# A change to a kernel

A Trainium2 kernel in raw Bass. Each change is traced through the code before it is run; then its result is given, and at the end why.

## The inputs

From the reference program:

~~~python
kernel_name = 'mk_conv_seq_d2_conv_nchw64_r4_80fe60'
~~~

The reference program's inputs, by name, type and shape:

~~~text
x: float32 [16, 16, 64, 64]
L0_conv_filt: float32 [16, 1, 9, 9]
L1_conv_weights: float32 [2304, 1]
~~~

## The kernel

This version passes the check below.

~~~python
import concourse.bass as bass
from concourse import mybir
from contextlib import ExitStack
def blur_binary_conv(nc, x, filt, weights, out):
    f32, i32, f8 = mybir.dt.float32, mybir.dt.int32, mybir.dt.float8e4
    ALU, ACT, AX = mybir.AluOpType, mybir.ActivationFunctionType, mybir.AxisListType
    B, C, H, W = x.shape
    K1 = filt.shape[2]
    K2 = 3
    CO = out.shape[1]
    PAD1 = K1 // 2
    S = 8
    NT = H // S
    NI = NT + 1
    SR, RQ = 2, 4
    GROUPS = C // 4
    PAIRS = C // 2
    HALVES = 2
    TH = NT // HALVES
    N = TH * NT * B
    STEPS = HALVES * GROUPS
    ROWS1 = 2 * S + S - 1
    ROW0 = S - 1
    PITCH = ROWS1 * S * 2
    TABLE = S * PITCH
    SLOTS = S + 2
    RUN = N // 4
    SLOT = 2 * S * RUN
    PAIR = SLOTS * SLOT
    R2, Q2 = 4, 2
    WINDOWS = 4
    GB = 4
    KINDS = 3
    MAIN, FROM_ABOVE, FROM_BELOW = range(KINDS)
    WLEN = KINDS * WINDOWS * 128
    RING, Y_RING = 4, 3
    KL = 4
    WARM_UP = 34
    COQ = 4
    table = nc.dram_tensor("filter_table", (C * TABLE,), f32)
    sign_words = nc.dram_tensor("sign_words", (HALVES * PAIRS * PAIR,), f32)
    weight_words = nc.dram_tensor("weight_words", (C * R2 * Q2 * WLEN // 4,), f32)
    ctx = ExitStack()
    with ctx:
        def sb(name, shape, dt):
            return ctx.enter_context(nc.sbuf_tensor(name, shape, dt))
        def sem(name):
            return ctx.enter_context(nc.semaphore(name))
        filt_pad = sb("filt_pad", [C, K1, 3 * S], f32)
        table_sb = sb("table_sb", [C, S, K1, S, 2], f32)
        w_in = sb("w_in", [C, CO, K2, K2], f32)
        w_out = sb("w_out", [128, C * K2 * K2], f32)
        w_abs = sb("w_abs", [128, C * K2 * K2], f32)
        w_sum = sb("w_sum", [128, 1], f32)
        scale = sb("scale", [128, 1], f32)
        w_rows = sb("w_rows", [C, R2, Q2, KINDS, WINDOWS, 128], f8)
        w_band = sb("w_band", [128, KINDS, WINDOWS, 128], f8)
        zeros = sb("zeros", [HALVES * PAIRS, SLOT], f32)
        x_raw = sb("x_raw", [128, GROUPS, NI, RQ, W], f32)
        x_edge = sb("x_edge", [128, GROUPS, 2, NI, RQ, S], f32)
        x_t = sb("x_t", [128, GROUPS, NI, NI, 32], f32)
        bands = sb("bands", [128, 2 * GROUPS, 2, 64, 2], f32)
        idle_sign = sb("idle_sign", [C, 1], f32)
        idle = sb("idle", [128, N], mybir.dt.bfloat16)
        ones_raw = sb("ones_raw", [128, 2, RQ, S], f32)
        ones_cols = sb("ones_cols", [128, 2, 32], f32)
        ones_t = sb("ones_t", [128, NI, NI], f32)
        flip_cols = sb("flip_cols", [128, NT * NT], i32)
        flip = sb("flip", [128, HALVES, TH * NT, B // 4], i32)
        sg = sb("sg", [128, HALVES, PAIRS, N], f8)
        taps = sb("taps", [128, HALVES, GB, 4, N], f8)
        y_cols = sb("y_cols", [128, Y_RING, N], f32)
        y_sb = sb("y_sb", [128, HALVES, CO // COQ, 2, S, W], f32)
        ps_a = [[ctx.enter_context(nc.psum_tensor(f"ps_a{a}{i}", [128, N], f32)) for i in range(2)]
                for a in range(2)]
        ps_b = [ctx.enter_context(nc.psum_tensor(f"ps_b{i}", [128, N], f32)) for i in range(RING)]
        filt_pad_zeroed, filt_loaded, w_loaded = sem("filt_pad_zeroed"), sem("filt_loaded"), sem("w_loaded")
        table_zeroed, table_filled, table_stored = sem("table_zeroed"), sem("table_filled"), sem("table_stored")
        pads_zeroed, edges_zeroed, edges_ready = sem("pads_zeroed"), sem("edges_zeroed"), sem("edges_ready")
        x_pool_loaded = sem("x_pool_loaded")
        x_loaded = [sem(f"x_loaded{G}") for G in range(GROUPS)]
        bands_loaded = [sem(f"bands_loaded{G}") for G in range(GROUPS)]
        tiles_ready = sem("tiles_ready")
        ones_set, ones_cut, ones_turned, ones_filled, ones_ready = (
            sem("ones_set"), sem("ones_cut"), sem("ones_turned"), sem("ones_filled"), sem("ones_ready"))
        idle_zeroed, sign_table_loaded = sem("idle_zeroed"), sem("sign_table_loaded")
        norm_done, flip_cols_ready, flip_ready = sem("norm_done"), sem("flip_cols_ready"), sem("flip_ready")
        abs_ready, sum_ready, scale_ready = sem("abs_ready"), sem("sum_ready"), sem("scale_ready")
        w_rows_zeroed, w_signs_placed, w_rows_ready = (
            sem("w_rows_zeroed"), sem("w_signs_placed"), sem("w_rows_ready"))
        w_rows_stored, w_band_loaded = sem("w_rows_stored"), sem("w_band_loaded")
        zeros_ready, slots_zeroed = sem("zeros_ready"), sem("slots_zeroed")
        sums_done, signs_taken, signs_ready = sem("sums_done"), sem("signs_taken"), sem("signs_ready")
        signs_stored = [sem(f"signs_stored{s}") for s in range(STEPS)]
        taps_pool_loaded = [sem(f"taps_pool_loaded{h}") for h in range(HALVES)]
        taps_loaded = [sem(f"taps_loaded{h}") for h in range(HALVES)]
        y_summed, y_scaled, y_turned = sem("y_summed"), sem("y_scaled"), sem("y_turned")
        sp_stored, act_stored, pool_stored = sem("sp_stored"), sem("act_stored"), sem("pool_stored")
        block = ctx.enter_context(nc.Block())
        def group(h, g):
            return [(h, g, j) for j in range(2)]
        SEAM = group(0, 0) + group(0, 1) + group(0, 2)
        LATE = group(0, 3) + [b for g in range(GB) for b in group(1, g)]
        BANKS = SEAM + LATE
        ORDER = [(0, 0), (1, 0), (0, 1), (0, 2), (1, 1), (0, 3), (1, 2), (1, 3)]
        def step(h, G):
            return ORDER.index((h, G))
        def load_x(eng, G, a, sr, u, done=None):
            p = 64 * a + 32 * sr
            first = 1 if sr == 0 else 0
            eng.dma_start(x_raw[p + u:p + 32:2, G, first:first + NT].rearrange("i t r w -> i t (r w)"),
                          bass.AP(x.tensor, ((4 * G + 2 * a + u) * H + RQ * (1 - sr)) * W,
                                  [[C * H * W, B], [S * W, NT], [1, RQ * W]])
                          ).then_inc(x_loaded[G] if done is None else done, 16)
        def filter_columns(odd, d):
            return (table_sb[:, :, :, KL * odd:KL * odd + KL, d],
                    bass.AP(filt_pad, S - 1 + S * d - 2 * (KL - 1) - odd,
                            [[K1 * 3 * S, C], [1, S], [3 * S, K1], [2, KL]]))
        def load_bands(eng, G, halves=range(2)):
            eng.wait_ge(table_zeroed, 16)
            eng.wait_ge(table_stored, 16)
            for u in range(2):
                for a in halves:
                    eng.dma_start(bands[64 * a:64 * a + 64, 2 * G + u].rearrange("k r m d -> k (r m d)"),
                                  bass.AP(table, (4 * G + 2 * a + u) * TABLE,
                                          [[2 * S, S], [PITCH, S], [1, 256]])).then_inc(bands_loaded[G], 16)
        X_PARTS = [(a, sr, u) for a in range(2) for sr in range(2) for u in range(2)]
        FIRST = 5
        def wait_x(eng, G):
            if G == 0:
                eng.wait_ge(x_pool_loaded, 16 * (8 - FIRST))
            eng.wait_ge(x_loaded[G], 16 * (8 if G else FIRST))
        def store_signs(eng, h, G, a):
            for u in range(2):
                eng.dma_start(bass.AP(sign_words, (h * PAIRS + 2 * G + a) * PAIR + SLOT + u * S * RUN,
                                      [[SLOT, S], [RUN, S], [1, RUN]]),
                              sg[64 * u:64 * u + 64, h, 2 * G + a].bitcast(f32)
                              ).then_inc(signs_stored[step(h, G)], 16)
        def load_taps(eng, h, G):
            eng.wait_ge(signs_stored[step(h, G)], 16 * 4)
            for a in range(2):
                p = 16 * (2 * G + a)
                eng.dma_start(taps[p:p + 16, h].rearrange("k g j n -> k g (j n)").bitcast(f32),
                              bass.AP(sign_words, (h * PAIRS + 2 * G + a) * PAIR,
                                      [[4 * RUN, 16], [2 * SLOT, GB], [1, 4 * RUN]])
                              ).then_inc((taps_pool_loaded if step(h, G) < STEPS - 2 else taps_loaded)[h], 16)
        STAGES = [(h, gp) for h in range(HALVES) for gp in range(2)]
        QUARTERS = [(q, tb) for q in range(COQ) for tb in range(2)]
        def store_stage(eng, h, gp, share, done):
            last = max(BANKS.index(b) for b in group(h, 2 * gp) + group(h, 2 * gp + 1))
            eng.wait_ge(y_turned, 2 * (last + 1))
            for q, tb in share:
                for tq in range(2):
                    t = TH * h + 2 * tb + tq
                    eng.dma_start(
                        bass.AP(out.tensor, (q * (CO // COQ) * H + t * S + 4 * gp) * W,
                                [[CO * H * W, B], [H * W, CO // COQ], [1, 4 * W]]),
                        y_sb[32 * q + tb:32 * q + 32:2, h, :, tq, 4 * gp:4 * gp + 4].rearrange(
                            "i c r w -> i c (r w)")).then_inc(done, 16)
        @block.sync
        def _(sp):
            sp.wait_ge(filt_pad_zeroed, 1)
            sp.dma_start(filt_pad[:, :, S - 1:S - 1 + K1], filt.rearrange("c a h w -> (c a) h w")
                         ).then_inc(filt_loaded, 16)
            for part in X_PARTS[:FIRST]:
                load_x(sp, 0, *part)
            load_bands(sp, 0, (0,))
            for part in X_PARTS[:4]:
                load_x(sp, 1, *part)
            load_bands(sp, 1, (0,))
            for part in X_PARTS[:4]:
                load_x(sp, 2, *part)
            for part in X_PARTS:
                load_x(sp, 3, *part)
            for s, (h, G) in enumerate(ORDER):
                sp.wait_ge(signs_ready, s + 1)
                store_signs(sp, h, G, 0)
            load_taps(sp, *ORDER[-1])
            for h, gp in STAGES[:-1]:
                store_stage(sp, h, gp, QUARTERS[:4], sp_stored)
            store_stage(sp, *STAGES[-1], QUARTERS[:3], sp_stored)
            sp.wait_ge(sp_stored, 16 * (3 * 8 + 6))
        @block.gpsimd
        def _(pool):
            for part in X_PARTS[FIRST:]:
                load_x(pool, 0, *part, x_pool_loaded)
            def pads(groups, n):
                nc.gpsimd.memset(x_edge[:, groups].rearrange("p g e t r q -> p (g e t r q)"), 0.0
                                 ).then_inc(edges_zeroed, 1)
                pool.wait_ge(edges_zeroed, n)
                for a in range(2):
                    p = 64 * a
                    nc.gpsimd.memset(x_raw[p:p + 32, groups, 0].rearrange("p g r w -> p g (r w)"), 0.0
                                     ).then_inc(pads_zeroed, 1)
                    nc.gpsimd.memset(x_raw[p + 32:p + 64, groups, NT].rearrange("p g r w -> p g (r w)"), 0.0
                                     ).then_inc(pads_zeroed, 1)
            def edges(G):
                wait_x(pool, G)
                pool.wait_ge(pads_zeroed, 8 if G else 4)
                nc.gpsimd.tensor_copy(x_edge[:, G, 0, :, :, PAD1:].rearrange("p t r q -> p (t r) q"),
                                      x_raw[:, G, :, :, 0:PAD1].rearrange("p t r q -> p (t r) q")
                                      ).then_inc(edges_ready, 1)
                nc.gpsimd.tensor_copy(x_edge[:, G, 1, :, :, 0:PAD1].rearrange("p t r q -> p (t r) q"),
                                      x_raw[:, G, :, :, W - PAD1:].rearrange("p t r q -> p (t r) q")
                                      ).then_inc(edges_ready, 1)
            pads(slice(0, 1), 1)
            edges(0)
            pool.dma_start(w_in[:, :, :, :].rearrange("c o y x -> c o (y x)"),
                           bass.AP(weights.tensor, 0, [[K2 * K2, C], [C * K2 * K2, CO], [1, K2 * K2]])
                           ).then_inc(w_loaded, 16)
            pool.dma_start(w_out[:, :],
                           bass.AP(weights.tensor, 0, [[C * K2 * K2, CO], [0, 128 // CO], [1, C * K2 * K2]])
                           ).then_inc(w_loaded, 16)
            pads(slice(1, GROUPS), 2)
            nc.gpsimd.memset(zeros[:, :], 0.0).then_inc(zeros_ready, 1)
            nc.gpsimd.memset(w_rows[:, :, :, :, :, :].rearrange("c r q k w m -> c (r q k w m)").bitcast(f32), 0.0
                             ).then_inc(w_rows_zeroed, 1)
            edges(1)
            load_bands(pool, 2)
            pool.wait_ge(zeros_ready, 1)
            for slot in (0, SLOTS - 1):
                pool.dma_start(bass.AP(sign_words, slot * SLOT, [[PAIR, HALVES * PAIRS], [1, SLOT]]),
                               zeros[:, :]).then_inc(slots_zeroed, 16)
            edges(2)
            load_bands(pool, 3)
            pool.wait_ge(slots_zeroed, 32)
            load_taps(pool, *ORDER[0])
            edges(3)
            load_taps(pool, *ORDER[1])
            pool.wait_ge(w_signs_placed, 16)
            for kind, to, of in ((FROM_ABOVE, 1, 3), (FROM_BELOW, 2, 0)):
                nc.gpsimd.tensor_copy(w_rows[:, to, :, kind].rearrange("c q w m -> c q (w m)"),
                                      w_rows[:, of, :, MAIN].rearrange("c q w m -> c q (w m)")
                                      ).then_inc(w_rows_ready, 1)
            pool.wait_ge(w_rows_ready, 2)
            for u in range(2):
                pool.dma_start(bass.AP(weight_words, u * Q2 * WLEN // 4,
                                       [[R2 * 2 * Q2 * WLEN // 4, PAIRS], [2 * Q2 * WLEN // 4, R2],
                                        [1, Q2 * WLEN // 4]]),
                               w_rows[u::2].rearrange("c r q k w m -> c r (q k w m)").bitcast(f32)
                               ).then_inc(w_rows_stored, 16)
            pool.wait_ge(w_rows_stored, 32)
            pool.dma_start(w_band[:, :, :, :].rearrange("p k w m -> p (k w m)").bitcast(f32),
                           bass.AP(weight_words, 0, [[WLEN // 4, 128], [1, WLEN // 4]])
                           ).then_inc(w_band_loaded, 16)
            for s in range(2, STEPS - 2):
                load_taps(pool, *ORDER[s])
            for h, gp in STAGES[:-1]:
                store_stage(pool, h, gp, QUARTERS[4:], pool_stored)
            store_stage(pool, *STAGES[-1], QUARTERS[3:6], pool_stored)
            pool.wait_ge(pool_stored, 16 * (3 * 8 + 6))
        @block.vector
        def _(dve):
            nc.vector.memset(filt_pad[:, :, :], 0.0).then_inc(filt_pad_zeroed, 1)
            nc.vector.memset(idle[:, :].bitcast(f32), 0.0).then_inc(idle_zeroed, 1)
            dve.wait_ge(filt_loaded, 16)
            for d in range(2):
                nc.vector.tensor_copy(*filter_columns(0, d)).then_inc(table_filled, 1)
            def turn(G, rows=slice(0, NI)):
                wait_x(dve, G)
                dve.wait_ge(pads_zeroed, 8 if G else 4)
                nc.vector.transpose(x_t[:, G, 1:NT, rows],
                                    x_raw[:, G, rows, :, PAD1:W - PAD1].rearrange("p t r (j q) -> p j (t r) q", q=S)
                                    ).then_inc(tiles_ready, 1)
                dve.wait_ge(edges_ready, 2 * G + 2)
                for e in range(2):
                    nc.vector.transpose(x_t[:, G, e * NT, rows],
                                        x_edge[:, G, e, rows].rearrange("p t r q -> p t (r q)")
                                        ).then_inc(tiles_ready, 1)
            def ones():
                nc.vector.memset(ones_raw[:, :, :, :], 1.0).then_inc(ones_set, 1)
                dve.wait_ge(ones_set, 1)
                nc.vector.memset(ones_raw[:, 0, :, 0:PAD1], 0.0).then_inc(ones_cut, 1)
                nc.vector.memset(ones_raw[:, 1, :, PAD1:], 0.0).then_inc(ones_cut, 1)
                dve.wait_ge(ones_cut, 2)
                nc.vector.transpose(ones_cols[:, :, :], ones_raw[:, :, :, :].rearrange("p e r q -> p e (r q)")
                                    ).then_inc(ones_turned, 1)
                nc.vector.memset(ones_t[:, :, :], 1.0).then_inc(ones_turned, 1)
                dve.wait_ge(ones_turned, 2)
                for e in range(2):
                    nc.vector.tensor_copy(ones_t[:, e * NT], ones_cols[:, e, 0:NI]).then_inc(ones_filled, 1)
                dve.wait_ge(ones_filled, 2)
                nc.vector.memset(ones_t[0:32, :, 0], 0.0).then_inc(ones_ready, 1)
                nc.vector.memset(ones_t[32:64, :, NT], 0.0).then_inc(ones_ready, 1)
            def flips():
                dve.wait_ge(norm_done, 1)
                nc.vector.tensor_scalar(flip_cols[:, :], ps_b[0][:, 0:NT * NT], 0.0, -2139062144.0,
                                        ALU.is_lt, ALU.mult).then_inc(flip_cols_ready, 1)
                dve.wait_ge(flip_cols_ready, 1)
                nc.vector.tensor_copy(flip[:, :, :, :].rearrange("p h t w -> p (h t) w"),
                                      flip_cols[:, :, None].to_broadcast([128, NT * NT, B // 4])
                                      ).then_inc(flip_ready, 1)
                dve.wait_ge(flip_ready, 1)
            def weight_scales():
                dve.wait_ge(w_loaded, 32)
                nc.vector.scalar_tensor_tensor(out=w_abs[:, :], in0=w_out[:, :], scalar=-1.0,
                                               in1=w_out[:, :], op0=ALU.mult, op1=ALU.max
                                               ).then_inc(abs_ready, 1)
                dve.wait_ge(abs_ready, 1)
                nc.vector.reduce_sum(w_sum[:, :], w_abs[:, :], axis=AX.X).then_inc(sum_ready, 1)
                dve.wait_ge(sum_ready, 1)
                nc.vector.tensor_scalar(scale[:, :], w_sum[:, :], 1.0 / (C * K2 * K2), None, ALU.mult
                                        ).then_inc(scale_ready, 1)
            def divide(s):
                h, G = ORDER[s]
                dve.wait_ge(signs_taken, 2 * s + 2)
                pair = sg[:, h, 2 * G:2 * G + 2].bitcast(i32)
                nc.vector.tensor_tensor(
                    pair, pair,
                    flip[:, h].rearrange("p t w -> p (t w)")[:, None, :].to_broadcast([128, 2, N // 4]),
                    ALU.bitwise_xor).then_inc(signs_ready, 1)
            def turn_back(b, h, g, j):
                dve.wait_ge(y_scaled, b + 1)
                for tq in range(2):
                    nc.vector.transpose(
                        y_sb[:, h, :, tq, 2 * g:2 * g + 2].rearrange("p c r (t j k) -> p t c r j k", j=2, k=4)[
                            :, :, :, :, j],
                        y_cols[:, b % Y_RING].rearrange("p (b q t i) -> p q t i b", b=2, q=2, t=NT)[:, tq]
                    ).then_inc(y_turned, 1)
            turn(0, slice(0, TH + 1))
            ones()
            turn(0, slice(TH + 1, NI))
            turn(1)
            flips()
            divide(0)
            divide(1)
            turn(2)
            divide(2)
            turn(3)
            divide(3)
            weight_scales()
            for s in range(4, STEPS):
                divide(s)
            for b, bank in enumerate(BANKS):
                turn_back(b, *bank)
        @block.scalar
        def _(act_e):
            act_e.wait_ge(idle_zeroed, 1)
            act_e.dma_start(bass.AP(table, 0, [[PITCH, C * S], [PITCH - ROW0 * 2 * S, 2], [1, ROW0 * 2 * S]]),
                            idle[:, 0:2 * 2 * ROW0 * 2 * S].bitcast(f32).rearrange("p (e n) -> p e n", e=2)
                            ).then_inc(table_zeroed, 16)
            nc.scalar.activation(idle_sign[:, :], idle[0:C, 0:1], ACT.Sign).then_inc(sign_table_loaded, 1)
            act_e.wait_ge(filt_loaded, 16)
            for d in range(2):
                to, of = filter_columns(1, d)
                nc.scalar.activation(to, of, ACT.Copy).then_inc(table_filled, 1)
            act_e.wait_ge(table_filled, 4)
            act_e.dma_start(bass.AP(table, ROW0 * 2 * S, [[TABLE, C], [PITCH, S], [1, K1 * 2 * S]]),
                            table_sb[:, :, :, :, :].rearrange("c q r k d -> c q (r k d)")).then_inc(table_stored, 16)
            load_bands(act_e, 0, (1,))
            for part in X_PARTS[4:]:
                load_x(act_e, 1, *part)
            load_bands(act_e, 1, (1,))
            for part in X_PARTS[4:]:
                load_x(act_e, 2, *part)
            def place_weight_signs():
                act_e.wait_ge(w_loaded, 32)
                act_e.wait_ge(w_rows_zeroed, 1)
                for rho in range(2):
                    for kappa in range(4):
                        for first in range(2):
                            s = first + kappa + 1
                            taps_x = slice(0, K2, 2) if first == 0 else slice(1, 2)
                            nw = 2 - first
                            rows = w_rows[:, :, s % 2, MAIN, s // 2:s // 2 + nw, 4 * rho + kappa::8]
                            r0 = R2 - 1 - rho
                            nc.scalar.activation(
                                rows[:, r0 - K2 + 1:r0 + 1].rearrange("c r w o -> c w r o"),
                                w_in[:, :, ::-1, taps_x].rearrange("c o y x -> c x y o"),
                                ACT.Sign, saturate=False).then_inc(w_signs_placed, 1)
            def take_signs(s):
                h, G = ORDER[s]
                for a in range(2):
                    act_e.wait_ge(sums_done, 2 * s + a + 1)
                    nc.scalar.activation(sg[:, h, 2 * G + a], ps_a[a][s % 2][:, :], ACT.Sign, saturate=False
                                         ).then_inc(signs_taken, 1)
            def send_signs(s):
                act_e.wait_ge(signs_ready, s + 1)
                store_signs(act_e, *ORDER[s], 1)
            def scale_sums(b):
                act_e.wait_ge(y_summed, b + 1)
                if b >= Y_RING:
                    act_e.wait_ge(y_turned, 2 * (b - Y_RING + 1))
                nc.scalar.activation(y_cols[:, b % Y_RING], ps_b[b % RING][:, :], ACT.Copy, scale=scale[:, 0:1]
                                     ).then_inc(y_scaled, 1)
            for s in range(STEPS):
                take_signs(s)
                send_signs(s)
                if s == 0:
                    place_weight_signs()
            load_taps(act_e, *ORDER[-2])
            act_e.wait_ge(scale_ready, 1)
            for b in range(len(BANKS)):
                scale_sums(b)
            store_stage(act_e, *STAGES[-1], QUARTERS[6:], act_stored)
            act_e.wait_ge(act_stored, 16 * 4)
        @block.tensor
        def _(pe):
            def blur(s):
                h, G = ORDER[s]
                if h == 0:
                    pe.wait_ge(bands_loaded[G], 16 * 4)
                    pe.wait_ge(tiles_ready, 3 * G + 6 if G else 3)
                elif G == 0:
                    pe.wait_ge(tiles_ready, 6)
                if s >= 2:
                    pe.wait_ge(signs_taken, 2 * (s - 2) + 2)
                shifts = [(dr, dc) for dr in range(2) for dc in range(2)]
                for i, (dr, dc) in enumerate(shifts):
                    for a in range(2):
                        rows = slice(64 * a, 64 * a + 64)
                        for u in range(2):
                            last = nc.tensor.matmul(
                                ps_a[a][s % 2][64 * u:64 * u + 64, :],
                                bands[rows, 2 * G + u, dr, :, dc],
                                x_t[rows, G, dc:dc + NT, TH * h + dr:TH * h + dr + TH, u::2].rearrange(
                                    "p j t i -> p t j i"),
                                start=(i == 0), stop=(i == len(shifts) - 1))
                        if i == len(shifts) - 1:
                            last.then_inc(sums_done, 1)
            def norm():
                pe.wait_ge(ones_ready, 2)
                for i, (dr, dc) in enumerate([(dr, dc) for dr in range(2) for dc in range(2)]):
                    for u in range(2):
                        last = nc.tensor.matmul(
                            ps_b[0][64 * u:64 * u + 64, 0:NT * NT], bands[0:64, 0, dr, :, dc],
                            ones_t[0:64, dc:dc + NT, dr:dr + NT].rearrange("p j t -> p t j"),
                            start=(i == 0), stop=(i == 3))
                last.then_inc(norm_done, 1)
            def window(j, w):
                col = 2 * j - 1 + w
                if col < 0:
                    return col % 4, slice(1, NT), slice(0, NT - 1)
                if col > 3:
                    return col % 4, slice(0, NT - 1), slice(1, NT)
                return col, slice(0, NT), slice(0, NT)
            def bank_sums(b, h, g, j):
                if b >= RING:
                    pe.wait_ge(y_scaled, b - RING + 1)
                elif b == 0:
                    pe.wait_ge(flip_ready, 1)
                bank = ps_b[b % RING][:, :].rearrange("m (t j i) -> m t j i", t=TH, j=NT)
                more = []
                if g == 0:
                    more.append((FROM_ABOVE, h, GB - 1, slice(1, TH), slice(0, TH - 1)))
                    if h == 1:
                        more.append((FROM_ABOVE, 0, GB - 1, slice(0, 1), slice(TH - 1, TH)))
                if g == GB - 1:
                    more.append((FROM_BELOW, h, 0, slice(0, TH - 1), slice(1, TH)))
                    if h == 0:
                        more.append((FROM_BELOW, 1, 0, slice(TH - 1, TH), slice(0, 1)))
                order = (1, 2, 0, 3)
                for w in order:
                    col, o, r = window(j, w)
                    last = nc.tensor.matmul(
                        bank[:, :, o], w_band[:, MAIN, w],
                        taps[:, h, GB - 1 - g, KL - 1 - col].rearrange("k (t j i) -> k t j i", t=TH, j=NT)[:, :, r],
                        start=(w == order[0]), stop=(w == order[-1] and not more), skip_group_check=True)
                for kind, h2, g2, to, of in more:
                    for w in order:
                        col, o, r = window(j, w)
                        last = nc.tensor.matmul(
                            bank[:, to, o], w_band[:, kind, w],
                            taps[:, h2, GB - 1 - g2, KL - 1 - col].rearrange("k (t j i) -> k t j i", t=TH, j=NT)[:, of, r],
                            start=False, stop=(w == order[-1] and to == more[-1][3]), skip_group_check=True)
                last.then_inc(y_summed, 1)
            def warm_up():
                pe.wait_ge(idle_zeroed, 1)
                for _ in range(WARM_UP):
                    nc.tensor.matmul(ps_b[RING - 1][:, :], idle[:, 0:128], idle[:, :], start=True, stop=True)
            warm_up()
            blur(0)
            norm()
            for s in range(1, STEPS):
                blur(s)
            pe.wait_ge(w_band_loaded, 16)
            pe.wait_ge(taps_pool_loaded[0], 16 * PAIRS)
            for b, bank in enumerate(SEAM):
                bank_sums(b, *bank)
            pe.wait_ge(taps_pool_loaded[1], 16 * (PAIRS - 4))
            pe.wait_ge(taps_loaded[1], 16 * 4)
            for b, bank in enumerate(LATE):
                bank_sums(len(SEAM) + b, *bank)
_INS = ["x", "L0_conv_filt", "L1_conv_weights"]
def kernel(**inputs):
    import numpy as _np
    import concourse.bacc as _bacc
    from concourse import mybir as _mybir
    from concourse.bass_utils import run_bass_kernel_spmd as _run
    nc = _bacc.Bacc("TRN2", target_bir_lowering=False, num_devices=1)
    arrays, args = {}, []
    for name in _INS:
        a = _np.ascontiguousarray(inputs[name])
        arrays[f"in_{name}_dram"] = a
        args.append(nc.dram_tensor(f"in_{name}_dram", a.shape, _mybir.dt.from_np(a.dtype), kind="ExternalInput").ap())
    dt = _mybir.dt.from_np(_np.dtype("float32"))
    args.append(nc.dram_tensor("out_0_dram", inputs["x"].shape, dt, kind="ExternalOutput").ap())
    blur_binary_conv(nc, *args)
    r = _run(nc, [arrays], core_ids=[0])
    return r.results[0]["out_0_dram"]
~~~

## The check

Each version is built for the chip and then run in the instruction-level simulator with its race detector on. The run must end, and the outputs must be finite and agree with the reference within bounds. A version can fail by a data race, a semaphore race, a deadlock, NaN or inf, wrong values, a read of memory that it has not written, or a refusal by the build. The simulator fills memory that was never written with NaN and refuses most reads of bytes that still belong to an earlier tile. The race detector takes semaphore waits and drains, with what follows from them, as order. Queue order serves between TensorE's matmuls and transposes, except in the row-tile case below; on another engine it does not order a compute instruction's write after an earlier compute instruction's read, whatever the distance. It also counts as data races, when nothing orders them, two engines on one PSUM bank and 32-partition quadrant, reads included; two matmuls from different row tiles of one tiling mode into one bank and quadrant; and two Pool instructions in which different Q7 cores both read or both write the same 16 partitions, the cores being counted from each operand's start partition. A wait on an engine's compute instruction covers its earlier compute instructions. Most reads of SBUF or PSUM bytes last written under another tensor's name are refused, padding included.

## Change 1, to the kernel above

~~~diff
--- before.py
+++ after.py
@@ -46,6 +46,7 @@
             return ctx.enter_context(nc.sbuf_tensor(name, shape, dt))
         def sem(name):
             return ctx.enter_context(nc.semaphore(name))
+        filt_sb = sb("filt_sb", [C, K1, K1], f32)
         filt_pad = sb("filt_pad", [C, K1, 3 * S], f32)
         table_sb = sb("table_sb", [C, S, K1, S, 2], f32)
         w_in = sb("w_in", [C, CO, K2, K2], f32)
@@ -74,11 +75,11 @@
         ps_a = [[ctx.enter_context(nc.psum_tensor(f"ps_a{a}{i}", [128, N], f32)) for i in range(2)]
                 for a in range(2)]
         ps_b = [ctx.enter_context(nc.psum_tensor(f"ps_b{i}", [128, N], f32)) for i in range(RING)]
-        filt_pad_zeroed, filt_loaded, w_loaded = sem("filt_pad_zeroed"), sem("filt_loaded"), sem("w_loaded")
+        filt_pad_zeroed, filt_padded, filt_loaded, w_loaded = sem("filt_pad_zeroed"), sem("filt_padded"), sem("filt_loaded"), sem("w_loaded")
         table_zeroed, table_filled, table_stored = sem("table_zeroed"), sem("table_filled"), sem("table_stored")
         pads_zeroed, edges_zeroed, edges_ready = sem("pads_zeroed"), sem("edges_zeroed"), sem("edges_ready")
-        x_pool_loaded = sem("x_pool_loaded")
         x_loaded = [sem(f"x_loaded{G}") for G in range(GROUPS)]
+        first_bands_loaded = sem("first_bands_loaded")
         bands_loaded = [sem(f"bands_loaded{G}") for G in range(GROUPS)]
         tiles_ready = sem("tiles_ready")
         ones_set, ones_cut, ones_turned, ones_filled, ones_ready = (
@@ -105,31 +106,26 @@
         ORDER = [(0, 0), (1, 0), (0, 1), (0, 2), (1, 1), (0, 3), (1, 2), (1, 3)]
         def step(h, G):
             return ORDER.index((h, G))
-        def load_x(eng, G, a, sr, u, done=None):
+        def load_x(eng, G, a, sr, u):
             p = 64 * a + 32 * sr
             first = 1 if sr == 0 else 0
             eng.dma_start(x_raw[p + u:p + 32:2, G, first:first + NT].rearrange("i t r w -> i t (r w)"),
                           bass.AP(x.tensor, ((4 * G + 2 * a + u) * H + RQ * (1 - sr)) * W,
                                   [[C * H * W, B], [S * W, NT], [1, RQ * W]])
-                          ).then_inc(x_loaded[G] if done is None else done, 16)
+                          ).then_inc(x_loaded[G], 16)
         def filter_columns(odd, d):
             return (table_sb[:, :, :, KL * odd:KL * odd + KL, d],
                     bass.AP(filt_pad, S - 1 + S * d - 2 * (KL - 1) - odd,
                             [[K1 * 3 * S, C], [1, S], [3 * S, K1], [2, KL]]))
-        def load_bands(eng, G, halves=range(2)):
+        def load_bands(eng, G, halves=range(2), done=None):
             eng.wait_ge(table_zeroed, 16)
             eng.wait_ge(table_stored, 16)
             for u in range(2):
                 for a in halves:
                     eng.dma_start(bands[64 * a:64 * a + 64, 2 * G + u].rearrange("k r m d -> k (r m d)"),
                                   bass.AP(table, (4 * G + 2 * a + u) * TABLE,
-                                          [[2 * S, S], [PITCH, S], [1, 256]])).then_inc(bands_loaded[G], 16)
-        X_PARTS = [(a, sr, u) for a in range(2) for sr in range(2) for u in range(2)]
-        FIRST = 5
-        def wait_x(eng, G):
-            if G == 0:
-                eng.wait_ge(x_pool_loaded, 16 * (8 - FIRST))
-            eng.wait_ge(x_loaded[G], 16 * (8 if G else FIRST))
+                                          [[2 * S, S], [PITCH, S], [1, 256]])
+                                  ).then_inc(bands_loaded[G] if done is None else done, 16)
         def store_signs(eng, h, G, a):
             for u in range(2):
                 eng.dma_start(bass.AP(sign_words, (h * PAIRS + 2 * G + a) * PAIR + SLOT + u * S * RUN,
@@ -159,31 +155,28 @@
                             "i c r w -> i c (r w)")).then_inc(done, 16)
         @block.sync
         def _(sp):
-            sp.wait_ge(filt_pad_zeroed, 1)
-            sp.dma_start(filt_pad[:, :, S - 1:S - 1 + K1], filt.rearrange("c a h w -> (c a) h w")
-                         ).then_inc(filt_loaded, 16)
-            for part in X_PARTS[:FIRST]:
-                load_x(sp, 0, *part)
-            load_bands(sp, 0, (0,))
-            for part in X_PARTS[:4]:
-                load_x(sp, 1, *part)
-            load_bands(sp, 1, (0,))
-            for part in X_PARTS[:4]:
-                load_x(sp, 2, *part)
-            for part in X_PARTS:
-                load_x(sp, 3, *part)
+            sp.dma_start(filt_sb[:, :, :], filt.rearrange("c a h w -> (c a) h w")).then_inc(filt_loaded, 16)
+            for G in range(GROUPS):
+                for a in range(2):
+                    for sr in range(2):
+                        for u in range(2):
+                            load_x(sp, G, a, sr, u)
             for s, (h, G) in enumerate(ORDER):
                 sp.wait_ge(signs_ready, s + 1)
                 store_signs(sp, h, G, 0)
             load_taps(sp, *ORDER[-1])
             for h, gp in STAGES[:-1]:
-                store_stage(sp, h, gp, QUARTERS[:4], sp_stored)
+                store_stage(sp, h, gp, QUARTERS[:3], sp_stored)
             store_stage(sp, *STAGES[-1], QUARTERS[:3], sp_stored)
-            sp.wait_ge(sp_stored, 16 * (3 * 8 + 6))
+            sp.wait_ge(sp_stored, 16 * (3 * 6 + 6))
         @block.gpsimd
         def _(pool):
-            for part in X_PARTS[FIRST:]:
-                load_x(pool, 0, *part, x_pool_loaded)
+            pool.dma_start(w_in[:, :, :, :].rearrange("c o y x -> c o (y x)"),
+                           bass.AP(weights.tensor, 0, [[K2 * K2, C], [C * K2 * K2, CO], [1, K2 * K2]])
+                           ).then_inc(w_loaded, 16)
+            pool.dma_start(w_out[:, :],
+                           bass.AP(weights.tensor, 0, [[C * K2 * K2, CO], [0, 128 // CO], [1, C * K2 * K2]])
+                           ).then_inc(w_loaded, 16)
             def pads(groups, n):
                 nc.gpsimd.memset(x_edge[:, groups].rearrange("p g e t r q -> p (g e t r q)"), 0.0
                                  ).then_inc(edges_zeroed, 1)
@@ -195,7 +188,7 @@
                     nc.gpsimd.memset(x_raw[p + 32:p + 64, groups, NT].rearrange("p g r w -> p g (r w)"), 0.0
                                      ).then_inc(pads_zeroed, 1)
             def edges(G):
-                wait_x(pool, G)
+                pool.wait_ge(x_loaded[G], 16 * 8)
                 pool.wait_ge(pads_zeroed, 8 if G else 4)
                 nc.gpsimd.tensor_copy(x_edge[:, G, 0, :, :, PAD1:].rearrange("p t r q -> p (t r) q"),
                                       x_raw[:, G, :, :, 0:PAD1].rearrange("p t r q -> p (t r) q")
@@ -204,29 +197,19 @@
                                       x_raw[:, G, :, :, W - PAD1:].rearrange("p t r q -> p (t r) q")
                                       ).then_inc(edges_ready, 1)
             pads(slice(0, 1), 1)
+            pool.wait_ge(pads_zeroed, 4)
+            pads(slice(1, GROUPS), 2)
+            pool.wait_ge(pads_zeroed, 8)
+            nc.gpsimd.memset(zeros[:, :], 0.0).then_inc(zeros_ready, 1)
+            load_bands(pool, 0, (0,))
             edges(0)
-            pool.dma_start(w_in[:, :, :, :].rearrange("c o y x -> c o (y x)"),
-                           bass.AP(weights.tensor, 0, [[K2 * K2, C], [C * K2 * K2, CO], [1, K2 * K2]])
-                           ).then_inc(w_loaded, 16)
-            pool.dma_start(w_out[:, :],
-                           bass.AP(weights.tensor, 0, [[C * K2 * K2, CO], [0, 128 // CO], [1, C * K2 * K2]])
-                           ).then_inc(w_loaded, 16)
-            pads(slice(1, GROUPS), 2)
-            nc.gpsimd.memset(zeros[:, :], 0.0).then_inc(zeros_ready, 1)
-            nc.gpsimd.memset(w_rows[:, :, :, :, :, :].rearrange("c r q k w m -> c (r q k w m)").bitcast(f32), 0.0
-                             ).then_inc(w_rows_zeroed, 1)
-            edges(1)
-            load_bands(pool, 2)
+            load_bands(pool, 1)
             pool.wait_ge(zeros_ready, 1)
             for slot in (0, SLOTS - 1):
                 pool.dma_start(bass.AP(sign_words, slot * SLOT, [[PAIR, HALVES * PAIRS], [1, SLOT]]),
                                zeros[:, :]).then_inc(slots_zeroed, 16)
-            edges(2)
-            load_bands(pool, 3)
-            pool.wait_ge(slots_zeroed, 32)
-            load_taps(pool, *ORDER[0])
-            edges(3)
-            load_taps(pool, *ORDER[1])
+            edges(1)
+            load_bands(pool, 2)
             pool.wait_ge(w_signs_placed, 16)
             for kind, to, of in ((FROM_ABOVE, 1, 3), (FROM_BELOW, 2, 0)):
                 nc.gpsimd.tensor_copy(w_rows[:, to, :, kind].rearrange("c q w m -> c q (w m)"),
@@ -239,25 +222,33 @@
                                         [1, Q2 * WLEN // 4]]),
                                w_rows[u::2].rearrange("c r q k w m -> c r (q k w m)").bitcast(f32)
                                ).then_inc(w_rows_stored, 16)
+            edges(2)
+            load_bands(pool, 3)
             pool.wait_ge(w_rows_stored, 32)
             pool.dma_start(w_band[:, :, :, :].rearrange("p k w m -> p (k w m)").bitcast(f32),
                            bass.AP(weight_words, 0, [[WLEN // 4, 128], [1, WLEN // 4]])
                            ).then_inc(w_band_loaded, 16)
-            for s in range(2, STEPS - 2):
+            pool.wait_ge(slots_zeroed, 32)
+            load_taps(pool, *ORDER[0])
+            edges(3)
+            for s in range(1, STEPS - 2):
                 load_taps(pool, *ORDER[s])
             for h, gp in STAGES[:-1]:
-                store_stage(pool, h, gp, QUARTERS[4:], pool_stored)
+                store_stage(pool, h, gp, QUARTERS[3:], pool_stored)
             store_stage(pool, *STAGES[-1], QUARTERS[3:6], pool_stored)
-            pool.wait_ge(pool_stored, 16 * (3 * 8 + 6))
+            pool.wait_ge(pool_stored, 16 * (3 * 10 + 6))
         @block.vector
         def _(dve):
             nc.vector.memset(filt_pad[:, :, :], 0.0).then_inc(filt_pad_zeroed, 1)
             nc.vector.memset(idle[:, :].bitcast(f32), 0.0).then_inc(idle_zeroed, 1)
+            dve.wait_ge(filt_pad_zeroed, 1)
             dve.wait_ge(filt_loaded, 16)
+            nc.vector.tensor_copy(filt_pad[:, :, S - 1:S - 1 + K1], filt_sb[:, :, :]).then_inc(filt_padded, 1)
+            dve.wait_ge(filt_padded, 1)
             for d in range(2):
                 nc.vector.tensor_copy(*filter_columns(0, d)).then_inc(table_filled, 1)
             def turn(G, rows=slice(0, NI)):
-                wait_x(dve, G)
+                dve.wait_ge(x_loaded[G], 16 * 8)
                 dve.wait_ge(pads_zeroed, 8 if G else 4)
                 nc.vector.transpose(x_t[:, G, 1:NT, rows],
                                     x_raw[:, G, rows, :, PAD1:W - PAD1].rearrange("p t r (j q) -> p j (t r) q", q=S)
@@ -317,8 +308,10 @@
                             :, :, :, :, j],
                         y_cols[:, b % Y_RING].rearrange("p (b q t i) -> p q t i b", b=2, q=2, t=NT)[:, tq]
                     ).then_inc(y_turned, 1)
+            ones()
+            nc.vector.memset(w_rows[:, :, :, :, :, :].rearrange("c r q k w m -> c (r q k w m)").bitcast(f32), 0.0
+                             ).then_inc(w_rows_zeroed, 1)
             turn(0, slice(0, TH + 1))
-            ones()
             turn(0, slice(TH + 1, NI))
             turn(1)
             flips()
@@ -340,19 +333,14 @@
                             idle[:, 0:2 * 2 * ROW0 * 2 * S].bitcast(f32).rearrange("p (e n) -> p e n", e=2)
                             ).then_inc(table_zeroed, 16)
             nc.scalar.activation(idle_sign[:, :], idle[0:C, 0:1], ACT.Sign).then_inc(sign_table_loaded, 1)
-            act_e.wait_ge(filt_loaded, 16)
+            act_e.wait_ge(filt_padded, 1)
             for d in range(2):
                 to, of = filter_columns(1, d)
                 nc.scalar.activation(to, of, ACT.Copy).then_inc(table_filled, 1)
             act_e.wait_ge(table_filled, 4)
             act_e.dma_start(bass.AP(table, ROW0 * 2 * S, [[TABLE, C], [PITCH, S], [1, K1 * 2 * S]]),
                             table_sb[:, :, :, :, :].rearrange("c q r k d -> c q (r k d)")).then_inc(table_stored, 16)
-            load_bands(act_e, 0, (1,))
-            for part in X_PARTS[4:]:
-                load_x(act_e, 1, *part)
-            load_bands(act_e, 1, (1,))
-            for part in X_PARTS[4:]:
-                load_x(act_e, 2, *part)
+            load_bands(act_e, 0, (1,), first_bands_loaded)
             def place_weight_signs():
                 act_e.wait_ge(w_loaded, 32)
                 act_e.wait_ge(w_rows_zeroed, 1)
@@ -383,11 +371,10 @@
                     act_e.wait_ge(y_turned, 2 * (b - Y_RING + 1))
                 nc.scalar.activation(y_cols[:, b % Y_RING], ps_b[b % RING][:, :], ACT.Copy, scale=scale[:, 0:1]
                                      ).then_inc(y_scaled, 1)
+            place_weight_signs()
             for s in range(STEPS):
                 take_signs(s)
                 send_signs(s)
-                if s == 0:
-                    place_weight_signs()
             load_taps(act_e, *ORDER[-2])
             act_e.wait_ge(scale_ready, 1)
             for b in range(len(BANKS)):
@@ -399,7 +386,9 @@
             def blur(s):
                 h, G = ORDER[s]
                 if h == 0:
-                    pe.wait_ge(bands_loaded[G], 16 * 4)
+                    if G == 0:
+                        pe.wait_ge(first_bands_loaded, 16 * 2)
+                    pe.wait_ge(bands_loaded[G], 16 * (4 if G else 2))
                     pe.wait_ge(tiles_ready, 3 * G + 6 if G else 3)
                 elif G == 0:
                     pe.wait_ge(tiles_ready, 6)
~~~

### Trace

1. Hunks in order.
   - New SBUF `filt_sb` [C, K1, K1].
   - Semaphores: `filt_padded` and `first_bands_loaded` added, `x_pool_loaded` removed.
   - `load_x` always increments `x_loaded[G]`. `load_bands` gains `done`. `X_PARTS`, `FIRST` and `wait_x` go.
   - SP: the filter goes to `filt_sb`, SP issues all x loads and no bands; store share `[:3]`.
   - Pool: weight DMAs first, both `pads` calls early, half of bands 0 and all of bands 1 to 3, `w_rows` memset removed, `edges` and `load_taps` reordered, share `[3:]`.
   - DVE: filter copy added, `ones()` earlier, `w_rows` memset added.
   - ACT: waits on `filt_padded`; `load_bands(act_e, 0, (1,), first_bands_loaded)`; no x loads; `place_weight_signs()` before the step loop.
   - PE: a second wait for G = 0.

2. Sizes. `x_raw[p + u:p + 32:2]` has 16 partitions, so B = 16. A 512-column bank fits N = TH·NT·B with NT = 8 and TH = 4. W = 64 and PAD1 = 4 fit seven columns of tiles, and K1 is 9. `ORDER` implies GROUPS = 4, so C = 16 and PAIRS = 8. `filt_sb` adds 324 bytes per partition. The large tensors (x_t 41472, x_raw 36864, y_sb 32768, taps 16384, w_rows 12288, and the rest) come to about 192 KB against about 213 KB usable, so there is room.

3. Is every name still defined? `wait_x` was called in `edges` and `turn`; both now say `wait_ge(x_loaded[G], 16 * 8)`. `X_PARTS` was used on SP, Pool and ACT, and all those loops are replaced. No stale name remains.

4. x loads. SP runs 2·2·2 = 8 DMAs for each G, giving 128 on `x_loaded[G]`. Waiters ask for 128, the full count, so partial DMA counts cannot satisfy the wait. Destinations are rows 1..8 on sr = 0 partitions and 0..7 on sr = 1; the pad memsets take row 0 and row NT = 8. They are disjoint.

5. Filter path. Could the copy into `filt_pad` outrun its memset? DVE waits `filt_pad_zeroed` 1 and `filt_loaded` 16, then copies into columns 7..15 of 24, then waits `filt_padded` 1. Its own `filter_columns(0, d)` follow that wait. ACT waits `filt_padded` 1, which carries both the memset and the copy. Operands are [16, 9, 9] fp32 in SBUF on both sides, starting at partition 0: legal. ACT and DVE write separate halves of `table_sb`, and the table store waits `table_filled` 4.

6. Bands. G = 0: Pool issues a = 0, u = 0 and 1, so `bands_loaded[0]` reaches 32; ACT issues a = 1, so `first_bands_loaded` reaches 32. PE waits 32 on each. G = 1, 2, 3: Pool issues four, 64, and PE waits 64. Each issuer waits `table_zeroed` and `table_stored`. `norm` reads bands[0:64, 0], already covered by the waits of `blur(0)`. Each semaphore has a single issuing queue.

7. Pool cores. The partial memsets start at 0, 32, 64 and 96; at 32, 64 and 96 the cores counted from the start differ from a 128-partition instruction. First `pads`: x_edge memset, wait `edges_zeroed` 1, four partial memsets. Then wait `pads_zeroed` 4 comes before the second full x_edge memset; wait `edges_zeroed` 2, four more, wait `pads_zeroed` 8, then `zeros`. Every change of core mapping between a full memset and the partial ones has a wait. `edges(0)` asks only for 4, but Pool has already passed 8. DVE's wait of 4 is met by the first four only, since the later four stand behind Pool's own wait of 4.

8. `w_rows`. The memset is now DVE's, with `w_rows_zeroed`; ACT waits for it and for `w_loaded` 32. The placements are 2·4·2 = 16, and Pool waits 16. Does Pool's copy, which writes kinds 1 and 2 zeroed by DVE, follow the memset? It does through ACT: memset, `w_rows_zeroed`, activations, `w_signs_placed` 16. The two stores follow `w_rows_ready` 2, and so see the zeros also. `w_in` and `w_out` are issued first on Pool; each reader waits 32.

9. Cycles. ACT now blocks on `w_rows_zeroed` before step 0. DVE reaches that memset after `table_filled` and `ones()`, whose waits are on its own increments and on `filt_loaded` from SP's filter DMA. Pool blocks on `w_signs_placed` before `edges(2)`; ACT needs only Pool's weight DMAs for it, issued at the top. DVE's `turn(1)` needs `edges_ready` 4, before that block. `flips` needs `norm`, needing bands 0 and ones. `divide(0)` and `divide(1)` need blurs (0,0) and (1,0), satisfied by group 0. `turn(2)` needs `edges(2)`, which waits for no sign of a later step.

10. The tightest spot: Pool runs `load_taps(ORDER[0])` before `edges(3)`. That needs `signs_stored[0]` = 64 from SP and ACT, which need `signs_ready` 1. `divide(0)` stands before `turn(3)` on DVE, and ACT's `send_signs(0)` needs nothing from group 3. No cycle forms. Steps 1..5 follow `edges(3)`; step 1 is consumed only by the sums. Blur 3, 5 and on need no taps.

11. Do the SP and ACT tap loads read the zero slots in order? `load_taps` covers 10 slots, including 0 and 9 written by Pool's DMAs, yet waits only `signs_stored`. SP has passed `signs_ready` 8; `divide(7)` follows `turn(3)`, which waited `edges_ready` 8, from `edges(3)`, issued after Pool's `slots_zeroed` 32. That chain survives the move because the wait still stands ahead of `edges(3)`. ACT passes `signs_ready` 8 in `send_signs(7)` before its load. Pool's own loads follow the wait directly.

12. Tap counts. h = 0 has steps 0, 2, 3, 5: eight DMAs, 128 = 16·PAIRS. h = 1 on Pool has steps 1 and 4: four DMAs, 64. `taps_loaded[1]` takes two from SP and two from ACT, 64. All agree.

13. `ones()` earlier: its internal waits are intact and `norm` waits `ones_ready` 2. `tiles_ready` still rises 3, 6, 9, 12, 15, matching 3, 6 and 3G + 6.

14. Stores. SP: 3 quarters × 2 = 6 per stage, 18 + 6, as awaited. Pool: 5 × 2 = 10 per stage, 30 + 6, as awaited. ACT: 2 × 2 = 4. Shares `[:3]`+`[3:]` and `[:3]`, `[3:6]`, `[6:]` each cover all eight once.

15. Weighing: no count, order or cycle fails. The riskiest access is the SP/ACT tap loads reading slots 0 and 9 in the reordered Pool stream; `pool.wait_ge(slots_zeroed, 32)` ahead of `edges(3)` closes it through `edges_ready` 8. The second is Pool writing `w_rows` after DVE's memset, closed by `pool.wait_ge(w_signs_placed, 16)`. The forecast is a pass.

Verdict before the run: it passes the check (chance of passing: 93 in 100).

### Result

The version passed the check. It also gave the right result on a Trainium2 chip.

## Why change 1 passed

A near version failed with a data race:

~~~text
RaceCondition: Single-core race (core 0)
WRITE(filt_pad) without proper synchronization with prior op WRITE(filt_pad) which is DVE instruction #1, but this WRITE is only synchronized with DVE instructions through #0.
Prior Instruction I-269 : DVE Memset out=[dt.float32@filt_pad_set:[[216, 16], [1, 216]]] mode=Const constant=0  update:S[filt_pad_zeroed]++1
Current Instruction I-272 : DVE TensorCopy wait:S[filt_loaded]>=16 out=[dt.float32@filt_pad_set+7:[[216, 16], [24, 9], [1, 9]]] in=[dt.float32@filt_sb_set:[[81, 16], [1, 81]]]  update:S[filt_padded]++1
~~~

From that version to this one:

~~~diff
--- before.py
+++ after.py
@@ -198,5 +198,7 @@
                                       ).then_inc(edges_ready, 1)
             pads(slice(0, 1), 1)
+            pool.wait_ge(pads_zeroed, 4)
             pads(slice(1, GROUPS), 2)
+            pool.wait_ge(pads_zeroed, 8)
             nc.gpsimd.memset(zeros[:, :], 0.0).then_inc(zeros_ready, 1)
             load_bands(pool, 0, (0,))
@@ -240,4 +242,5 @@
             nc.vector.memset(filt_pad[:, :, :], 0.0).then_inc(filt_pad_zeroed, 1)
             nc.vector.memset(idle[:, :].bitcast(f32), 0.0).then_inc(idle_zeroed, 1)
+            dve.wait_ge(filt_pad_zeroed, 1)
             dve.wait_ge(filt_loaded, 16)
             nc.vector.tensor_copy(filt_pad[:, :, S - 1:S - 1 + K1], filt_sb[:, :, :]).then_inc(filt_padded, 1)
~~~

The easiest place to break was `filt_pad`. In the passing kernel SP ran `sp.wait_ge(filt_pad_zeroed, 1)` before its DMA into that tensor, and DVE then waited `filt_loaded`, so the DMA's completion also carried the memset. Change 1 sends the DMA to `filt_sb` without SP's wait. `filt_loaded` therefore says nothing about the memset, while DVE becomes the second writer of `filt_pad`.

`dve.wait_ge(filt_pad_zeroed, 1)` restores the order. The near version lacks it. The message names the pair: memset I-269 and tensor copy I-272, both writing `filt_pad`, the copy waiting only on `S[filt_loaded]>=16`. The copy's region starts at element 7, inside the memset's 216 elements.

The deciding rule comes from the message: the second DVE write needs a wait, queue order being insufficient. The VectorE page of the Trainium skill says DRAIN is not a data-visibility fence and measures stale same-engine reads after writes; it gives no case of two writes. The near version on a chip is not run.

Downstream, `filt_padded` releases DVE's and ACT's `filter_columns` reads. The Pool waits on `pads_zeroed` also differ, but this message does not concern them, and their absence alone is not run.

The trace in hindsight. The forecast was right. Step 5 decided it: it asked whether the copy could outrun the memset and closed that with the wait on `filt_pad_zeroed`, the line whose absence the near version's message shows.

The recount agrees: `w_signs_placed` 16, `tiles_ready` 3, 6, 9, 12, 15, `bands_loaded[0]` 32 plus `first_bands_loaded` 32, tap counts 128, 64 and 64, stores 24 of SP, 36 of Pool and 4 of ACT.

Step 15 ranked the zero slots and `w_rows` as riskiest and left out `filt_pad`, though step 5 had closed it. The pass settles the doubts over deadlock, the zero slots and Pool core order for the checker. No step rested on left-out lines.

To carry over, when a DMA into a buffer is moved to a staging tensor without the issuing queue's wait on the buffer's memset, and an engine copy fills that buffer instead, check that a wait or an explicit drain orders the copy after the memset, even on the same Vector engine, because the DMA's completion no longer carries that order.
